# A change to a kernel

A Trainium2 kernel in raw Bass. Each change is traced through the code before it is run; then its result is given, and at the end why.

## The inputs

From the reference program:

~~~python
kernel_name = 'mk_xattn_seq_d1_seqx_r2_432b35'
~~~

The reference program's inputs, by name, type and shape:

~~~text
x: float32 [16, 256, 512]
ctx_1024: float32 [16, 256, 512]
fside_BxSx2_0: float32 [16, 256, 2]
fside_BxS2x2_0: float32 [16, 256, 2]
mask_BxS2_bf1: bool [16, 256]
L0_xattn_q_norm_g: float32 [512]
L0_xattn_q_norm_b: float32 [512]
L0_xattn_kv_norm_g: float32 [512]
L0_xattn_kv_norm_b: float32 [512]
L0_xattn_in_proj_w: float32 [1536, 512]
L0_xattn_in_proj_b: float32 [1536]
L0_xattn_out_proj_w: float32 [512, 512]
L0_xattn_out_proj_b: float32 [512]
L0_xattn_spatial_scale: float32 [16]
L0_xattn_spatial_offset: float32 [16]
L0_xattn_mlp_norm_g: float32 [512]
L0_xattn_mlp_norm_b: float32 [512]
L0_xattn_mlp_w1: float32 [2048, 512]
L0_xattn_mlp_b1: float32 [2048]
L0_xattn_mlp_w2: float32 [512, 2048]
L0_xattn_mlp_b2: float32 [512]
~~~

## The kernel

This version passes the check below. Parts that the changes do not touch are left out, as marked.

~~~python
import itertools
from contextlib import ExitStack
import concourse.bass as bass
from concourse import mybir
F32 = mybir.dt.float32
F16 = mybir.dt.float16
BF16 = mybir.dt.bfloat16
U8 = mybir.dt.uint8
ALU = mybir.AluOpType
ACT = mybir.ActivationFunctionType
AX = mybir.AxisListType
P = 128
# ... lines 13 to 23 left out
        self.engine, self.reached = engine, {}
    def wait_ge(self, sem, value):
        if value > self.reached.get(id(sem), 0):
            self.reached[id(sem)] = value
            self.engine.wait_ge(sem, value)
def due(slot, first, every, count):
    k, rest = divmod(slot - first, every)
    return (k,) if rest == 0 and 0 <= k < count else ()
def build_block(nc, x, ctx, tok_xy, q_xy, mask, w_qkv, w_o, w_1, w_2, cols, b_o, b_2, sp_scale, sp_offset, out, w2_dram):
    B, L, D = x.shape
    T = ctx.shape[1]
    H = sp_scale.shape[1]
    HD = D // H
    FF = w_1.shape[1]
    KT = D // P
    LC, TC = L // P, T // P
    HG, HPG = H // 4, 4
    MT = FF // P
# ... lines 42 to 47 left out
    with es:
        ARENA, ARENA_END = 16512, 229344
        at, top = {}, [ARENA]
        def sb(name, shape, dt, off=None):
            size = mybir.dt.size(dt)
            for n in shape[1:]:
                size *= n
            if off is None:
                off = top[0]
                top[0] += (size + 31) // 32 * 32
                assert top[0] <= ARENA_END, (name, top[0])
            at[name] = off
            return nc.alloc_sbuf_tensor_at(name, shape, dt, offset=off)
        SOFT_RING, NAT_RING, PT_RING, STACK_RING, DIST_RING, X1_RING, U_RING, HID_RING, W2_RING = 6, 4, 6, 2, 2, 6, 2, 2, 3
        CH, XT_RING, C_STAGES = 4, 3, 3
        cols_sb = sb("cols", [P, cols.shape[1]], F32)
# ... lines 64 to 71 left out
        neg_max = sb("neg_max", [P, SOFT_RING, LC], F32)
        shift = sb("shift", [P, 6], F32)
        row_sum = sb("row_sum", [P, SOFT_RING, LC], F32)
# ... lines 75 to 82 stand in the diff
        norm = sb("norm", [P, 13], F32)
        inv = sb("inv", [P, 13], F32)
        gain = sb("gain", [P, 3, KT], F32)
        gain_1 = sb("gain_1", [P, 4, KT], F32)
        b_scale = sb("b_scale", [P, 2], F32)
        factor = sb("factor", [P, 5], F32)
        up_scale = sb("up_scale", [P, 4], F32)
        w_2_scale = sb("w_2_scale", [P, 4], F32)
# ... lines 91 to 97 stand in the diff
        b_o_sb = sb("b_o", [P, D], F32)
        b_2_sb = sb("b_2", [P, D], F32)
        w_sec = [sb(f"w_{n}", [P, 2, KT, D], F16) for n in "qkvo"]
        w_1_sb = sb("w_1", [P, 2, KT, FF], F16)
        w_2_sb = sb("w_2", [P, W2_RING, 2, D], F16)
        raw = sb("raw", [P, 4, D], F32)
        x1_n = sb("x1_n", [P, D], F32)
        x_nat = sb("x_nat", [P, 2, 2, D], F16)
# ... lines 106 to 111 left out
        v_parts = sb("v_parts", [P, 2, TC, 2, D], F16)
        pT_whole = sb("pT_whole", [P, PT_RING, TC, L], F32, at["pT"])
        v_whole = sb("v_whole", [P, 2, TC, D], F32, at["v_parts"])
        dist = sb("dist", [P, DIST_RING, LC, T], F32)
        attnT = sb("attnT", [P, 2, 2, HG, L], F16)
        x1 = sb("x1", [P, X1_RING, D], F32)
        h_nat = sb("h_nat", [P, 2, 2, D], F16)
        tok_rows = sb("tok_rows", [P, 2, T], F32, at["h_nat"])
        hT = sb("hT", [P, 2, 2, 2 * KT, P], F16)
        u = sb("u", [P, U_RING, CH, L], F32)
# ... lines 122 to 129 stand in the diff
        row_q = sb("row_q", [P, P], F32, at["h_nat"] + 2 * D * 2)
        rows_1 = sb("rows_1", [P, D], F32, at["x1"] + (KT + 1) * D * 4)
        bias_v = sb("bias_v", [P, KT, P], F32, at["x1"] + KT * D * 4)
        mask_u8 = sb("mask_u8", [B, T], U8, at["x1"] + (KT + 1) * D * 4)
        cols_sq = sb("cols_sq", [P, cols.shape[1]], F32, at["x1"] + (KT + 1) * D * 4 + T)
        mask_row = sb("mask_row", [B, T], F16, at["x1"] + (KT + 1) * D * 4 + 2 * T)
        def bank(name):
            return es.enter_context(nc.psum_tensor(name, [P, 512], F32))
# ... lines 138 to 141 left out
        ps_up = [bank("ps_up0"), bank("ps_up1")]
        ps_down = [bank("ps_down0"), bank("ps_down1")]
        def sem(name):
            return es.enter_context(nc.semaphore(name))
        def sems(name, count):
            return [sem(f"{name}{i}") for i in range(count)]
        DMA = 16
        G_Q, B_Q, G_KV, B_KV, B_IN, G_M, B_M, B_1 = 0, 4, 8, 12, 16, 28, 32, 36
        SEC_Q, SEC_K, SEC_V, SEC_O = range(4)
        ITEM, GROUP, BATCH = 1, HPG, H
        W1, W2 = range(2)
        N_CHUNKS = MT // CH
# ... lines 154 to 163 left out
        N_STEPS = B * MT
        FIRST_SLOT, LAST_SLOT = -32, DOWN + N_STEPS + 4
        s_cols, s_small, s_bo, s_b2, s_mask, s_id = [sem(n) for n in ("s_cols", "s_small", "s_bo", "s_b2", "s_mask", "s_id")]
        s_raw, s_st, s_ag, s_ve, s_rs, s_ap = sems("s_raw", 4), sem("s_st"), sem("s_ag"), sem("s_ve"), sem("s_rs"), sem("s_ap")
        s_xhi, s_xlo, s_xt = sem("s_xhi"), sem("s_xlo"), sems("s_xt", 4)
        s_qk, s_qkhi, s_qklo, s_stack = sem("s_qk"), sem("s_qkhi"), sem("s_qklo"), sems("s_stack", STACK_RING)
        s_v, s_vhi, s_vlo = sem("s_v"), sem("s_vhi"), sem("s_vlo")
        s_xy, s_sq, s_d2, s_dist, s_mrow = sem("s_xy"), sem("s_sq"), sem("s_d2"), sem("s_dist"), sem("s_mrow")
        s_bias, s_score, s_max, s_exp, s_one, s_inv, s_phi, s_plo = [
            sem(n) for n in ("s_bias", "s_score", "s_max", "s_exp", "s_one", "s_inv", "s_phi", "s_plo")]
        s_pnorm, s_turn, s_whole = sem("s_pnorm"), sem("s_turn"), sem("s_whole")
        s_pt, s_pv, s_ahi, s_alo = sems("s_pt", PT_RING), sem("s_pv"), sem("s_ahi"), sem("s_alo")
        s_res, s_xbo, s_o, s_x1, s_xb2 = sems("s_res", X1_RING), sem("s_xbo"), sem("s_o"), sem("s_x1"), sem("s_xb2")
        s_hst, s_hag, s_hve, s_hrs, s_hap = [sem(n) for n in ("s_hst", "s_hag", "s_hve", "s_hrs", "s_hap")]
        s_hhi, s_hlo, s_ht = sem("s_hhi"), sem("s_hlo"), sems("s_ht", 2)
        s_m1, s_u, s_gelu, s_hidhi, s_hidlo, s_m2, s_out = [
# ... lines 180 to 187 stand in the diff
        s_gram, s_spread, s_top = sem("s_gram"), sem("s_spread"), sem("s_top")
# ... lines 189 to 202 stand in the diff
        def p_unit(G):
            return 1.0 if G < FIRST_HG else 1.0 / P_SCALE
        def n_hi(w, k):
# ... lines 206 to 212 left out
        def n_qk(G, which):
            return 2 * G + which + 1
        def n_stack(G):
# ... lines 216 to 222 stand in the diff
            return (s_vhi, n_half(b, tt)) if b < 2 else (s_vlo, n_half(b, tt) - FIRST_TILES)
        vo_uses = []
        for slot in range(FIRST_SLOT, LAST_SLOT):
# ... lines 226 to 236 left out
        x_rows = x.rearrange("b (c p) d -> (b c) p d", p=P)
        c_rows = ctx.rearrange("b (c p) d -> (b c) p d", p=P)
        out_rows = out.rearrange("b (c p) d -> (b c) p d", p=P)
# ... lines 240 to 249 stand in the diff
        mask_kept = stack[97:97 + B, 0, 0, 0, :]
        def row_of(sec):
            return row_q if sec == SEC_Q else row_kv
# ... lines 253 to 260 left out
        def at_tile(slot, steady, *early):
            for b, slots in enumerate(early):
                yield from ((b, n) for n in range(4) if slot == slots[n])
            for n in range(4):
                for b in due(slot, steady[n] + BATCH * len(early), BATCH, B - len(early)):
                    yield b + len(early), n
        def at_pair(slot, steady, *early):
            for b, slots in enumerate(early):
                yield from ((b, which) for which in range(2) if slot == slots[which])
            for which in range(2):
                for b in due(slot, steady[which] + BATCH * len(early), BATCH, B - len(early)):
                    yield b + len(early), which
# ... lines 273 to 285 left out
        def qk_bias(G, which):
            sec = SEC_Q if which else SEC_K
            return bias_qkv[:, sec * KT + G % HG:sec * KT + G % HG + 1]
        def w_src(sec):
            src = w_o if sec == SEC_O else w_qkv[:, sec * D:(sec + 1) * D]
            return src.rearrange("(k p) n -> p k n", p=P)
        def c_half(n, half_of):
            if n < N_CHUNKS:
                rows = w_1[2 * half_of * P:(2 * half_of + 2) * P, n * D:(n + 1) * D]
            else:
                m = KT * (n - N_CHUNKS) + 2 * half_of
                rows = w_2[m * P:(m + 2) * P, :]
# ... lines 298 to 305 stand in the diff
            return w_2_sb[:, s % W2_RING, :, :].bitcast(F32).rearrange("p w n -> p (w n)")
        def sync_program(engine):
            e, gate = engine, Gate(engine)
# ... lines 309 to 311 left out
            def load_coordinates(b):
                gate.wait_ge(s_sq, 4 * b)
                gate.wait_ge(s_ht[0], DMA * (b - 2))
                e.dma_start(tok_rows[:], tok_xy[b:b + 1].to_broadcast([P, 2, T])).then_inc(s_xy, DMA)
# ... lines 316 to 345 left out
            def h_turn(b, tt):
                gate.wait_ge(s_hlo, n_half(b, tt))
                gate.wait_ge(s_m1, MT * (b - 1))
                gate.wait_ge(s_wlo, n_piece(2 * N_CHUNKS - 3, KT - 1))
# ... lines 350 to 356 stand in the diff
                gate.wait_ge(s_store[ring], DMA * (t // X1_RING))
                e.dma_start(x1[:, ring, :], x_rows[t]).then_inc(s_res[ring], DMA)
            def load_w2(s):
                ring = s % W2_RING
                gate.wait_ge(s_w2st[ring], DMA * ((MT - 1 - ring) // W2_RING + 1))
                gate.wait_ge(s_m2, s - W2_RING + 1)
                e.dma_start(w2_stage(s), w2_dram[s % MT]).then_inc(s_w2[ring], DMA)
            def store_out(t):
                gate.wait_ge(s_out, t + 1)
                e.dma_start(out_rows[t], x1[:, t % X1_RING, :]).then_inc(s_store[t % X1_RING], DMA)
            def load_weight(sec):
                e.dma_start(w_stage[sec][:], w_src(sec)).then_inc(s_w[sec - SEC_V], DMA)
            def load_quarters(sec):
                for k in range(KT):
                    e.dma_start(w_stage[sec][:, k, :], w_src(sec)[:, k, :]).then_inc((s_wk if sec == SEC_K else s_wq)[k], DMA)
            def load_chunk(n, half_of):
                if n >= C_STAGES:
                    gate.wait_ge(s_wlo, n_piece(n - C_STAGES, 2 * half_of + 1))
                    gate.wait_ge(s_brow, 3 + min(n - C_STAGES + 1, N_CHUNKS))
                dst = c_stage[n % C_STAGES][:, 2 * half_of:2 * half_of + 2, :]
                e.dma_start(dst, c_half(n, half_of)).then_inc(s_wc[n % C_STAGES][half_of], DMA)
            def store_w2(s):
                gate.wait_ge(s_wlo, n_piece(N_CHUNKS, s))
                e.dma_start(w2_dram[s], w2_stage(s)).then_inc(s_w2st[s % W2_RING], DMA)
            def load_small():
                e.dma_start(scale_neg[:], sp_scale.to_broadcast([P, H])).then_inc(s_small, DMA)
                e.dma_start(offset_sb[:], sp_offset.to_broadcast([P, H])).then_inc(s_small, DMA)
# ... lines 384 to 386 left out
            def load_out_bias():
                e.dma_start(b_o_sb[:], b_o.to_broadcast([P, D])).then_inc(s_bo, DMA)
            def load_mlp_bias():
                e.dma_start(b_2_sb[:], b_2.to_broadcast([P, D])).then_inc(s_b2, DMA)
# ... lines 391 to 436 left out
        def tensor_program(engine):
            e, gate = engine, Gate(engine)
            def weight_bias(sec):
                gate.wait_ge(s_cols, DMA)
                b_ln = B_Q if sec == SEC_Q else B_KV
                if sec == SEC_V:
                    gate.wait_ge(s_row, ROW_Q)
                for k in range(KT):
                    if sec == SEC_V:
                        gate.wait_ge(s_w[0], DMA)
                    else:
                        gate.wait_ge((s_wk if sec == SEC_K else s_wq)[k], DMA)
                    for q in range(KT):
                        mm = e.matmul(ps_bias[sec][32 * q:32 * q + 1, 0:P], cols_sb[:, b_ln + k:b_ln + k + 1], w_stage[sec][:, k, q * P:(q + 1) * P],
                                      start=(k == 0), stop=(k == KT - 1))
                mm.then_inc(s_brow)
            def turn_bias(sec):
                gate.wait_ge(s_row, AT[sec] + 1)
                gate.wait_ge(s_id, ID_EYE)
                e.transpose(bias_turned(ps_bias[sec], 1), row_of(sec)[0:ROWS, :], ident[0:ROWS, 0:ROWS]).then_inc(s_bturn)
            def turn_bias_1():
                gate.wait_ge(s_row, ROW_1)
                for c in range(N_CHUNKS):
                    mm = e.transpose(bias_turned(ps_bias_1, c), rows_1[0:ROWS, c * P:(c + 1) * P], ident[0:ROWS, 0:ROWS])
                mm.then_inc(s_bturn)
            def w1_bias(c, k):
                gate.wait_ge(s_wc[c % C_STAGES][k // 2], n_staged(c))
                for q in range(KT):
                    mm = e.matmul(ps_bias_1[32 * q:32 * q + 1, c * P:(c + 1) * P], cols_sb[:, B_M + k:B_M + k + 1], staged(c, k)[:, q * P:(q + 1) * P],
                                  start=(k == 0), stop=(k == KT - 1))
                if k == KT - 1:
                    mm.then_inc(s_brow)
            def value_bias_out():
                gate.wait_ge(s_bcol, BIAS_V)
                gate.wait_ge(s_w[1], DMA)
                for k in range(KT):
                    mm = e.matmul(ps_pv[:], bias_v[:, k, :], w_stage[SEC_O][:, k, :], start=(k == 0), stop=(k == KT - 1))
                mm.then_inc(s_brow_o)
            def column_totals():
                gate.wait_ge(s_colsum, 1)
                gate.wait_ge(s_id, ID_ONES)
# ... lines 478 to 520 stand in the diff
                    b, hg = divmod(G, HG)
                    for which, sec in ((0, SEC_K), (1, SEC_Q)):
                        for tt in range(LC):
                            gate.wait_ge(s_xt[2 * which + tt], DMA * (b + 1))
                        gate.wait_ge(s_qklo, n_qk(G, which) - 1)
                        gate.wait_ge(s_wlo, AT[sec] + 1)
                        for k in range(KT):
                            for wp, xp in PASSES:
                                last = (k, wp, xp) == (KT - 1,) + PASSES[-1]
                                mm = e.matmul(ps_qk[:, which * L:(which + 1) * L], w_sec[sec][:, wp, k, hg * P:(hg + 1) * P],
                                              xT_of(b, which)[:, :, xp * KT + k, :], start=(k, wp, xp) == (0, 0, 0), stop=last)
                                if last:
                                    mm.then_inc(s_qk)
                                yield
            def vo_project():
                for use in vo_uses:
                    kind, b, tt = use
                    if kind == "v":
                        gate.wait_ge(s_xt[tt], DMA * (b + 1))
                        gate.wait_ge(s_wlo, AT[SEC_V] + 1)
                    else:
                        gate.wait_ge(s_alo, 4 * b + 4)
                        gate.wait_ge(s_wlo, AT[SEC_O] + 1)
                    gate.wait_ge(*vo_empty(use))
                    for k in range(KT):
                        for xp, wp in PASSES:
                            first, last = (k, xp, wp) == (0, 0, 0), (k, xp, wp) == (KT - 1,) + PASSES[-1]
                            if kind == "v":
                                mm = e.matmul(ps_vo[:], xT_of(b, 0)[:, tt, xp * KT + k, :],
                                              w_sec[SEC_V][:, wp, k, :], start=first, stop=last)
                            else:
                                mm = e.matmul(ps_vo[:], attnT[:, b % 2, xp, k, tt * P:(tt + 1) * P],
                                              w_sec[SEC_O][:, wp, k, :], start=first, stop=last)
                            if last:
                                mm.then_inc(s_v if kind == "v" else s_o)
                            yield
            def scores(i):
# ... lines 558 to 561 left out
                for lc in range(LC):
                    mm = e.matmul(ps_s[:, lc * T:(lc + 1) * T], stack[0:97, ring, j, query, lc * P:(lc + 1) * P],
                                  stack[0:97, ring, j, 1 - query, :], start=True, stop=True)
                mm.then_inc(s_score)
            def turn(i):
# ... lines 567 to 570 left out
                for tc in range(TC):
                    for lc in range(LC):
                        at_col = tc * L + lc * P
                        mm = e.transpose(ps_down[i % 2][:, at_col:at_col + P], soft[:, ring, lc, tc * P:(tc + 1) * P], ident[:])
                mm.then_inc(s_turn)
            def attend_whole(G):
# ... lines 577 to 581 left out
                for tc in range(TC):
                    for j in range(HPG):
                        h = hg * HPG + j
                        mm = e.matmul(ps_pv[32 * j:32 * j + 32, 0:L], v_whole[:, b, tc, h * HD:(h + 1) * HD],
                                      pT_whole[:, (4 * G + j) % PT_RING, tc, :], start=(tc == 0), stop=(tc == TC - 1))
                mm.then_inc(s_pv)
            def attend(G):
# ... lines 589 to 594 left out
                for n, (tc, pp, vp) in enumerate(rounds):
                    for j in range(HPG):
                        h = hg * HPG + j
                        mm = e.matmul(ps_pv[32 * j:32 * j + 32, 0:L], v_parts[:, b % 2, tc, vp, h * HD:(h + 1) * HD],
                                      pT[:, (4 * G + j) % PT_RING, pp * LC * TC + tc:(pp + 1) * LC * TC:TC, :],
                                      start=(n == 0), stop=(n == len(rounds) - 1))
                mm.then_inc(s_pv)
            def mlp_up(s):
                b, m = divmod(s, MT)
                for tt in range(LC):
                    gate.wait_ge(s_ht[tt], DMA * (b + 1))
                gate.wait_ge(s_wlo, n_piece(N_CHUNKS - 1, KT - 1))
                gate.wait_ge(s_u, s - 1)
                gate.wait_ge(s_n2, N_W)
                gate.wait_ge(s_bcol, BIAS_1)
                for k in range(KT):
                    for wp, xp in PASSES:
                        mm = e.matmul(ps_up[s % 2][:, 0:L], w_1_sb[:, wp, k, m * P:(m + 1) * P], hT[:, b % 2, :, xp * KT + k, :],
                                      start=(k, wp, xp) == (0, 0, 0), stop=(k, wp, xp) == (KT - 1,) + PASSES[-1])
                mm.then_inc(s_m1)
            def mlp_down(s):
                b, m = divmod(s, MT)
                chunk, i = divmod(s, CH)
# ... lines 618 to 624 stand in the diff
                    for hp, wp in PASSES:
                        mm = e.matmul(ps_down[tt][:], hid[:, chunk % HID_RING, i, hp, tt * P:(tt + 1) * P], w_2_sb[:, s % W2_RING, wp, :],
                                      start=(m == 0 and (hp, wp) == PASSES[0]), stop=(m == MT - 1 and (hp, wp) == PASSES[-1]))
                mm.then_inc(s_m2)
            def clear_rows():
                e.matmul(ps_bias_1[:], w_sec[SEC_K][:, HI, 0, 0:P], w_sec[SEC_K][:, HI, 0, :], start=True, stop=True)
# ... lines 631 to 634 left out
            def keep_busy(bank, count):
                gate.wait_ge(s_wlo, AT[SEC_K] + 1)
                for _ in range(count):
                    e.matmul(bank[:], w_sec[SEC_K][:, HI, 0, 0:P], w_sec[SEC_K][:, HI, 0, :], start=True, stop=True)
            STEPS = KT * len(PASSES)
            SLOT_STEPS = 14
            VO_FILL = 6
            qk, vo, vo_ready = qk_project(), vo_project(), 0
            for slot in range(FIRST_SLOT, LAST_SLOT + 1):
# ... lines 644 to 646 left out
                for at_slot, count in ((-30, 1), (-28, 1), (-8, 8), (-6, 6)):
                    if slot == at_slot:
# ... lines 649 to 651 left out
                for i in due(slot, 3, ITEM, FIRST):
                    turn(i)
                for sec, at_slot in ((SEC_K, -31), (SEC_Q, -29), (SEC_V, -3)):
                    if slot == at_slot:
# ... lines 656 to 660 left out
                for s in due(slot, UP, ITEM, N_STEPS):
                    mlp_up(s)
                for which in range(2):
                    for G in due(slot, QK_PROJ + 2 * which, GROUP, N_HG):
                        for _ in range(STEPS):
                            next(qk)
# ... lines 667 to 673 stand in the diff
                if slot == -6:
                    turn_bias(SEC_Q)
                if slot == 1:
# ... lines 677 to 686 stand in the diff
                    vo_ready += STEPS * len(due(slot, V_PROJ[tt], BATCH, B))
                    vo_ready += STEPS * len(due(slot, O_PROJ[tt], BATCH, B))
                vo_done = min(VO_FILL, vo_ready)
                for _ in range(vo_done):
                    next(vo)
                vo_ready -= vo_done
                for G in due(slot, 8, GROUP, FIRST_HG):
                    attend_whole(G)
                for G in due(slot, 9 + GROUP * FIRST_HG, GROUP, N_HG - FIRST_HG):
                    attend(FIRST_HG + G)
                for i in due(slot, UP, ITEM, N_ITEMS - 1 - UP):
# ... lines 698 to 704 stand in the diff
                    keep_busy(ps_down[slot % 2], max(0, SLOT_STEPS - taken))
                for s in due(slot, DOWN, ITEM, N_STEPS):
                    mlp_down(s)
        def scalar_program(engine):
            e, gate = engine, Gate(engine)
# ... lines 710 to 727 stand in the diff
                    gate.wait_ge(s_bturn, ROW_K)
                e.activation(row_of(sec)[0:ROWS, :], bias_rows(ps_bias[sec]), ACT.Copy).then_inc(s_row)
            def bias_rows_1():
                gate.wait_ge(s_brow, 3 + N_CHUNKS)
                gate.wait_ge(s_mkept, DMA)
                gate.wait_ge(s_colsum, 1)
                e.activation(rows_1[0:ROWS, :], ps_bias_1[0:ROWS, :], ACT.Copy).then_inc(s_row)
            def weight_hi(sec, pieces):
                gate.wait_ge(s_gs, GAINED_Q if sec == SEC_Q else GS[AT[sec]])
                for k in pieces:
                    scale = factor[:, 2:3] if sec == SEC_O else gain[:, sec, k:k + 1]
                    e.activation(w_sec[sec][:, HI, k, :], w_stage[sec][:, k, :], ACT.Copy, scale=scale).then_inc(s_whi)
            def w1_hi(c, k):
                gate.wait_ge(s_gs, GS[AT_W1 + c])
                gate.wait_ge(s_wlo, 2)
                gate.wait_ge(s_brow, 2)
                e.activation(w_1_sb[:, HI, k, c * D:(c + 1) * D], staged(c, k), ACT.Copy, scale=gain_1[:, c, k:k + 1]).then_inc(s_whi)
            def w2_hi(s):
                c, m = divmod(s, CH)
                gate.wait_ge(s_gs, GS[AT_W2 + c])
                gate.wait_ge(s_w2st[s % W2_RING], DMA * (s // W2_RING))
                e.activation(w_2_sb[:, s % W2_RING, HI, :], staged(N_CHUNKS + c, m), ACT.Copy, scale=w_2_scale[:, c:c + 1]).then_inc(s_whi)
# ... lines 750 to 765 left out
            def exps(i):
# ... lines 767 to 769 left out
                for lc in range(LC):
                    gate.wait_ge(s_max, 2 * i + lc + 1)
                    e.activation(soft[:, ring, lc, :], soft[:, ring, lc, :], ACT.Exp, scale=-1.0, bias=neg_max[:, ring, lc:lc + 1],
                                 accum_out=row_sum[:, ring, lc:lc + 1]).then_inc(s_exp)
# ... lines 774 to 801 left out
            def up_out(s):
# ... lines 803 to 808 left out
                e.activation(u[:, chunk % U_RING, i, :], ps_up[s % 2][:, 0:L], ACT.Identity, scale=up_scale[:, chunk % N_CHUNKS:chunk % N_CHUNKS + 1],
                             bias=bias_1[:, s % MT:s % MT + 1]).then_inc(s_u)
            def mlp_gelu(chunk):
                gate.wait_ge(s_u, CH * (chunk + 1))
                tile = u[:, chunk % U_RING, :, :]
                e.activation(tile, tile, ACT.Gelu).then_inc(s_gelu)
            for slot in range(FIRST_SLOT, LAST_SLOT + 1):
# ... lines 816 to 828 left out
                for i in due(slot, 0, ITEM, N_ITEMS):
# ... lines 830 to 837 left out
                for s in due(slot, UP, ITEM, N_STEPS):
# ... lines 839 to 842 left out
                for sec, at_slot in ((SEC_K, -24), (SEC_Q, -24), (SEC_V, 0)):
                    if slot == at_slot:
                        bias_row(sec)
                if slot == 17:
                    bias_rows_1()
                for sec, at_slot in ((SEC_K, -25), (SEC_Q, -20), (SEC_V, -3)):
                    if slot == at_slot:
# ... lines 850 to 863 stand in the diff
                    for b in after_first(slot, -1 + c, 7 + c):
                        dist_square(b, c)
                for step in due(slot, 2, ITEM, MT):
                    w1_hi(*divmod(step, KT))
                for s in due(slot, 18, ITEM, MT):
                    w2_hi(s)
                for chunk in due(slot, UP + CH - 1, CH, B * N_CHUNKS):
# ... lines 871 to 873 left out
        def vector_program(engine):
            e, gate = engine, Gate(engine)
            def column_sums():
                gate.wait_ge(s_colsq, 1)
                e.tensor_reduce(sums[:, 0:13], cols_sq[:].rearrange("p (s k) -> p s k", k=KT), AX.X, ALU.add).then_inc(s_colsum)
            def mix_columns():
                gate.wait_ge(s_tot, 1)
                for n, (g, shift) in enumerate(((2, 3), (0, 1), (7, 8))):
                    e.scalar_tensor_tensor(out=mix[:, n:n + 1], in0=ps_tot[:, shift:shift + 1], scalar=1.0 / D, in1=sums[:, g:g + 1],
                                           op0=ALU.mult, op1=ALU.add).then_inc(s_mix)
# ... lines 884 to 900 stand in the diff
                    gate.wait_ge(s_mix, 4)
                    e.tensor_scalar(mine, square, bias_d[:, bias:bias + 1], TINY, ALU.add, ALU.max).then_inc(s_n2)
                else:
                    e.tensor_scalar(mine, square, TINY, None, ALU.max).then_inc(s_n2)
            def gains(w):
                gate.wait_ge(s_pow, w + 1)
# ... lines 907 to 909 left out
                if w < AT[SEC_O]:
                    sec = {AT[s]: s for s in (SEC_K, SEC_Q, SEC_V)}[w]
                    g = G_Q if sec == SEC_Q else G_KV
                    e.tensor_scalar(gain[:, sec, :], cols_sb[:, g:g + KT], my_inv, W_SCALE, ALU.mult, ALU.mult).then_inc(s_gs)
                    if sec != SEC_V:
                        e.tensor_scalar(b_scale[:, sec:sec + 1], my_inv, A_SCALE, None, ALU.mult).then_inc(s_gs)
                elif w == AT[SEC_O]:
                    e.tensor_scalar(factor[:, 2:3], my_inv, W_SCALE_WIDE, None, ALU.mult).then_inc(s_gs)
                    e.scalar_tensor_tensor(out=factor[:, 3:4], in0=mine, scalar=1.0 / (A_SCALE * W_SCALE_WIDE),
                                           in1=norm[:, AT[SEC_V]:AT[SEC_V] + 1], op0=ALU.mult, op1=ALU.mult).then_inc(s_gs)
                elif w < AT_W2:
                    c = w - AT_W1
                    e.tensor_scalar(gain_1[:, c, :], cols_sb[:, G_M:G_M + KT], my_inv, W_SCALE_WIDE, ALU.mult, ALU.mult).then_inc(s_gs)
                    if c == N_CHUNKS - 1:
                        e.tensor_scalar(up_scale[:], norm[:, AT_W1:AT_W2], 1.0 / (H_SCALE * W_SCALE_WIDE), None, ALU.mult).then_inc(s_gs)
                else:
                    c = w - AT_W2
                    e.tensor_scalar(w_2_scale[:, c:c + 1], my_inv, W_SCALE_WIDE, None, ALU.mult).then_inc(s_gs)
            def score_factors():
                key, query = slice(AT[SEC_K], AT[SEC_K] + 1), slice(AT[SEC_Q], AT[SEC_Q] + 1)
                e.scalar_tensor_tensor(out=factor[:, 0:1], in0=norm[:, query], scalar=-SCORE_SCALE / A_SCALE ** 2,
                                       in1=norm[:, key], op0=ALU.mult, op1=ALU.mult).then_inc(s_gs)
                e.scalar_tensor_tensor(out=factor[:, 1:2], in0=inv[:, query], scalar=A_SCALE ** 2 / SCORE_SCALE,
                                       in1=inv[:, key], op0=ALU.mult, op1=ALU.mult).then_inc(s_gs)
            def hidden_norm():
                e.tensor_tensor(hid_norm[:, 0, :], norm[:, AT_W2:N_W], norm[:, AT_W1:AT_W2], ALU.mult).then_inc(s_n2)
                gate.wait_ge(s_n2, N_W + 1)
                e.tensor_tensor(hid_norm[:, 1, :], hid_norm[:, 0, :], hid_norm[:, 0, :], ALU.mult).then_inc(s_n2)
                gate.wait_ge(s_n2, N_W + 2)
                e.tensor_reduce(norm2[:, N_W:N_W + 1], hid_norm[:, 1, :], AX.X, ALU.add).then_inc(s_n2)
                gate.wait_ge(s_n2, N_W + 3)
                e.tensor_scalar(norm2[:, N_W:N_W + 1], norm2[:, N_W:N_W + 1], TINY, None, ALU.max).then_inc(s_n2)
            def hidden_scales():
                gate.wait_ge(s_pow, N_W + 1)
                e.reciprocal(inv[:, N_W:N_W + 1], norm[:, N_W:N_W + 1]).then_inc(s_invw)
                gate.wait_ge(s_invw, N_W + 1)
                e.tensor_scalar(hid_scale[:], norm[:, AT_W2:N_W], inv[:, N_W:N_W + 1], A_SCALE, ALU.mult, ALU.mult).then_inc(s_gs)
                e.tensor_scalar(factor[:, 4:5], norm[:, N_W:N_W + 1], 1.0 / (A_SCALE * W_SCALE_WIDE), None, ALU.mult).then_inc(s_gs)
            def small_negate():
                gate.wait_ge(s_small, 3 * DMA)
                e.tensor_scalar(q_neg[:], q_neg[:], -1.0, None, ALU.mult).then_inc(s_cst)
            def small_scale():
                gate.wait_ge(s_gs, GS[AT[SEC_Q]])
                e.tensor_scalar(scale_neg[:], scale_neg[:], factor[:, 1:2], -1.0, ALU.mult, ALU.mult).then_inc(s_cst)
                e.tensor_scalar(offset_sb[:], offset_sb[:], factor[:, 1:2], None, ALU.mult).then_inc(s_cst)
            def bias_column(sec):
                part = slice(sec * KT, (sec + 1) * KT)
                gate.wait_ge(s_bturn, AT[sec] + 1)
                e.tensor_tensor(bias_qkv[:, part], bias_columns(ps_bias[sec], 1), cols_sb[:, B_IN + sec * KT:B_IN + (sec + 1) * KT], ALU.add).then_inc(s_bcol)
                gate.wait_ge(s_bcol, 2 * AT[sec] + 1)
                gate.wait_ge(s_gs, GAINED_Q if sec == SEC_Q else GS[AT[sec]])
# ... lines 961 to 967 stand in the diff
                gate.wait_ge(s_tv, 1)
                e.tensor_copy(bias_v[:], bias_qkv[:, part].rearrange("p (k o) -> p k o", o=1).to_broadcast([P, KT, P])).then_inc(s_bcol)
            def bias_out():
# ... lines 971 to 973 left out
            def bias1_columns():
                gate.wait_ge(s_bturn, ROW_1)
                turned = ps_bias_1[:].rearrange("p (m r) -> p m r", m=MT)[:, :, 0]
                e.tensor_tensor(bias_1[:], turned, cols_sb[:, B_1:B_1 + MT], ALU.add).then_inc(s_bcol)
            def weight_lo(sec, pieces):
                for k in pieces:
                    gate.wait_ge(s_whi, n_hi(AT[sec], k))
                    scale = factor[:, 2:3] if sec == SEC_O else gain[:, sec, k:k + 1]
                    sub = e.scalar_tensor_tensor(out=w_sec[sec][:, LO, k, :], in0=w_stage[sec][:, k, :], scalar=scale,
# ... lines 983 to 985 left out
            def w1_lo(c, k):
                gate.wait_ge(s_whi, n_hi(AT_W1 + c, k))
# ... lines 988 to 990 left out
                e.scalar_tensor_tensor(out=w_1_sb[:, LO, k, c * D:(c + 1) * D], in0=staged(c, k), scalar=gain_1[:, c, k:k + 1],
                                       in1=w_1_sb[:, HI, k, c * D:(c + 1) * D], op0=ALU.mult, op1=ALU.subtract).then_inc(s_wlo)
            def w2_lo(s):
                c, m = divmod(s, CH)
                gate.wait_ge(s_whi, n_hi(AT_W2, s))
# ... lines 996 to 1060 left out
            def add_residual(b, tt):
# ... lines 1062 to 1065 left out
                gate.wait_ge(s_gs, GS[AT[SEC_O]])
                e.scalar_tensor_tensor(out=tile, in0=ps_vo[:], scalar=factor[:, 3:4], in1=tile, op0=ALU.mult, op1=ALU.add).then_inc(s_x1)
            def h_stats(b, tt):
# ... lines 1069 to 1071 left out
                e.bn_stats(stats[:, 4 + tt, :], x1[:, t % X1_RING, :]).then_inc(s_hst)
# ... lines 1073 to 1079 left out
            def hid_lo(chunk):
                gate.wait_ge(s_hidhi, chunk + 1)
                e.scalar_tensor_tensor(out=hid[:, chunk % HID_RING, :, LO, :], in0=u[:, chunk % U_RING, :, :], scalar=hid_scale[:, chunk % N_CHUNKS:chunk % N_CHUNKS + 1],
                                       in1=hid[:, chunk % HID_RING, :, HI, :], op0=ALU.mult, op1=ALU.subtract).then_inc(s_hidlo)
            def mlp_out(t):
                tile = x1[:, t % X1_RING, :]
                gate.wait_ge(s_m2, MT * (t // 2 + 1))
                gate.wait_ge(s_xb2, t + 1)
                e.scalar_tensor_tensor(out=tile, in0=ps_down[t % 2][:], scalar=factor[:, 4:5], in1=tile, op0=ALU.mult, op1=ALU.add).then_inc(s_out)
            for slot in range(FIRST_SLOT, LAST_SLOT + 1):
                if slot == -31:
                    column_sums()
                for i in due(slot, 0, ITEM, N_ITEMS):
# ... lines 1093 to 1112 stand in the diff
                        gains(w)
                if slot == 31:
                    hidden_norm()
# ... lines 1116 to 1119 left out
                if slot == -21:
                    bias_column(SEC_K)
                if slot == -5:
                    bias_column(SEC_Q)
# ... lines 1124 to 1176 left out
        def gpsimd_program(engine):
            e, gate = engine, Gate(engine)
            def norm_root(w):
                gate.wait_ge(s_n2, w + 1 if w < N_W else N_W + 4)
                gate.wait_ge(s_id, ID_HALF)
                e.tensor_tensor(norm[:, w:w + 1], norm2[:, w:w + 1], half[:, 0, 0:1], ALU.pow).then_inc(s_pow)
# ... lines 1183 to 1195 left out
            def h_apply(b, tt):
# ... lines 1197 to 1200 left out
                e.tensor_scalar(x1_n[:], x1[:, t % X1_RING, :], shift[:, 4 + tt:5 + tt], rstd[:, 4 + tt:5 + tt], ALU.add, ALU.mult).then_inc(s_hap)
# ... lines 1202 to 1206 left out
                    gate.wait_ge(s_xt[n - 2], DMA * (b + 1))
                e.tensor_scalar(x_nat[:, n % 2, HI, :], raw[:, n, :], 1.0, 1.0, ALU.mult, ALU.mult).then_inc(s_xhi)
            def h_hi(b, tt):
# ... lines 1210 to 1216 stand in the diff
                d = dist[:, b % DIST_RING, :, :]
                e.tensor_tensor(d, d, sq[:], ALU.add).then_inc(s_d2)
            def p_normalise(i):
# ... lines 1220 to 1232 left out
            def bias_tile(i):
# ... lines 1234 to 1237 left out
                gate.wait_ge(s_cst, 3)
                e.tensor_scalar(soft[:, i % SOFT_RING, :, :], dist[:, b % DIST_RING, :, :], scale_neg[:, h:h + 1], offset_sb[:, h:h + 1],
                                ALU.mult, ALU.add).then_inc(s_bias)
            def hid_hi(chunk):
                gate.wait_ge(s_gelu, chunk + 1)
                gate.wait_ge(s_m2, CH * (chunk - HID_RING + 1))
                gate.wait_ge(s_gs, GS_ALL)
                gate.wait_ge(s_wlo, n_piece(2 * N_CHUNKS - 1, KT - 1))
# ... lines 1246 to 1308 left out
        block = es.enter_context(nc.Block())
# ... lines 1310 to 1314 left out
def kernel(**inputs):
# ... lines 1316 to 1320 left out
    B, L, D = x.shape
# ... lines 1322 to 1346 left out
    x1 = nc.dram_tensor("x1_scratch", (B * L // P, P, D), F32).ap()
    build_block(nc, *aps, out, x1)
    return run_bass_kernel_spmd(nc, [arrays], core_ids=[0]).results[0]["out_0"]
~~~

## The check

Each version is built for the chip and then run in the instruction-level simulator with its race detector on. The run must end, and the outputs must be finite and agree with the reference within bounds. A version can fail by a data race, a semaphore race, a deadlock, NaN or inf, wrong values, a read of memory that it has not written, or a refusal by the build. The simulator fills memory that was never written with NaN and refuses most reads of bytes that still belong to an earlier tile. The race detector takes semaphore waits and drains, with what follows from them, as order. Queue order serves between TensorE's matmuls and transposes, except in the row-tile case below; on another engine it does not order a compute instruction's write after an earlier compute instruction's read, whatever the distance. It also counts as data races, when nothing orders them, two engines on one PSUM bank and 32-partition quadrant, reads included; two matmuls from different row tiles of one tiling mode into one bank and quadrant; and two Pool instructions in which different Q7 cores both read or both write the same 16 partitions, the cores being counted from each operand's start partition. A wait on an engine's compute instruction covers its earlier compute instructions. Most reads of SBUF or PSUM bytes last written under another tensor's name are refused, padding included.

## Change 1, to the kernel above

~~~diff
--- before.py
+++ after.py
@@ -75,8 +75,7 @@
         row_one = sb("row_one", [P, SOFT_RING, LC], F32)
         row_inv = sb("row_inv", [P, SOFT_RING, LC], F32)
         sums = sb("sums", [P, 17], F32)
-        ssq = sb("ssq", [P, 8], F32)
-        w_ssq = sb("w_ssq", [P, 2, KT], F32)
+        ssq = sb("ssq", [P, 12], F32)
         mix = sb("mix", [P, 3], F32)
         bias_d = sb("bias_d", [P, 9], F32)
         norm2 = sb("norm2", [P, 13], F32)
@@ -91,7 +90,7 @@
         hid_norm = sb("hid_norm", [P, 2, 4], F32)
         hid_scale = sb("hid_scale", [P, 4], F32)
         one = sb("one", [P, 1], F32)
-        mix_top = sb("mix_top", [P, 1], F32)
+        mix_top = sb("mix_top", [P, 3], F32)
         ident = sb("ident", [P, P], F32)
         bias_qkv = sb("bias_qkv", [P, 3 * KT], F32)
         bias_1 = sb("bias_1", [P, MT], F32)
@@ -122,8 +121,7 @@
         hid = sb("hid", [P, HID_RING, CH, 2, L], F16)
         w_stage = [sb(f"w_stage{i}", [P, KT, D], F32, at["w_1"] + i * KT * D * 4) for i in range(4)]
         c_stage = [sb(f"c_stage{i}", [P, KT, D], F32, off) for i, off in enumerate((at["u"], at["hid"], at["hT"]))]
-        square_out = sb("square_out", [P, KT * D], F32, at["x1"])
-        diag_out = sb("diag_out", [P, P], F32, at["h_nat"] + 2 * D * 2)
+        diag_out = sb("diag_out", [P, P], F32)
         mask_f32 = sb("mask_f32", [B, T], F32, at["x1"] + (KT + 1) * D * 4 + 4 * T)
         sq = sb("sq", [P, LC, T], F32, at["x1_n"])
         row_kv = sb("row_kv", [P, P], F32, at["x1"] + KT * D * 4)
@@ -180,8 +178,8 @@
             sem(n) for n in ("s_m1", "s_u", "s_gelu", "s_hidhi", "s_hidlo", "s_m2", "s_out")]
         s_w2, s_store = sems("s_w2_", W2_RING), sems("s_store", X1_RING)
         s_w, s_wk, s_wq, s_wc = sems("s_w", 2), sems("s_wk", KT), sems("s_wq", KT), [sems(f"s_wc{i}_", 2) for i in range(C_STAGES)]
-        s_colsq, s_colsum, s_wsq, s_tot, s_mix, s_n2, s_pow, s_gs, s_cst = [
-            sem(n) for n in ("s_colsq", "s_colsum", "s_wsq", "s_tot", "s_mix", "s_n2", "s_pow", "s_gs", "s_cst")]
+        s_colsq, s_colsum, s_tot, s_mix, s_n2, s_pow, s_gs, s_cst = [
+            sem(n) for n in ("s_colsq", "s_colsum", "s_tot", "s_mix", "s_n2", "s_pow", "s_gs", "s_cst")]
         s_whi, s_wlo, s_w2st, s_invw, s_wh = sem("s_whi"), sem("s_wlo"), sems("s_w2st", W2_RING), sem("s_invw"), sem("s_wh")
         s_mkept, s_tv, s_brow, s_bcol, s_brow_o, s_bo_all = sem("s_mkept"), sem("s_tv"), sem("s_brow"), sem("s_bcol"), sem("s_brow_o"), sem("s_bo_all")
         s_row, s_bturn = sem("s_row"), sem("s_bturn")
@@ -189,14 +187,15 @@
         ID_ONES, ID_HALF, ID_FILL, ID_STACK, ID_EYE = 1, 3, 4, 6, 8
         AT = {SEC_K: 0, SEC_Q: 1, SEC_V: 2, SEC_O: 3}
         N_W, AT_W1, AT_W2 = 12, 4, 8
-        WSQ = (KT, 2 * KT, 2 * KT + 1, 2 * KT + 2)
         BIAS_K, BIAS_Q, BIAS_V, BIAS_1 = 2, 4, 5, 6
         GS = list(itertools.accumulate((2, 4, 1, 2) + (1, 1, 1, 2) + (1, 1, 1, 1)))
         GS_ALL = GS[-1] + 2
         GAINED_Q = GS[0] + 2
-        TOTAL = (-30, -28, -4, -2) + tuple(range(0, 32, 4))
-        NORM = (-28, -25, -3, -1) + tuple(range(1, 33, 4))
-        GAIN = (-27, -24, -3, 0) + tuple(range(2, 34, 4))
+        GRAM = (-31, -29, -6, -2, -2) + tuple(range(2, 28, 4))
+        DIAGONAL = (-29, -26, -6, -1, -1) + tuple(range(3, 29, 4))
+        TOTAL = (-30, -28, -4, -1, -1) + tuple(range(4, 32, 4))
+        NORM = (-28, -25, -3, 0, 0) + tuple(range(5, 33, 4))
+        GAIN = (-27, -24, -3, 1, 1) + tuple(range(6, 34, 4))
         ROW_K, ROW_Q, ROW_V, ROW_1 = 1, 2, 3, 4
         def n_piece(n, k):
             return 4 + KT * n + k + 1
@@ -216,7 +215,6 @@
             return DMA * (HPG * (G // STACK_RING + 1) + G // HG + 1)
         def n_pt(i):
             return DMA * (i // PT_RING - (FIRST - 1 - i % PT_RING) // PT_RING)
-        GRAM = -2
         QK_PROJ = -7
         V_PROJ, O_PROJ, H_APPLY = (0, 4), (23, 25), (25, 27)
         def v_ready(b, tt):
@@ -240,10 +238,11 @@
         ps_bias = {SEC_K: ps_down[0], SEC_Q: ps_down[1], SEC_V: ps_pv}
         ROWS = 32 * (KT - 1) + 1
         ps_bias_1, ps_tot = ps_up[1], ps_up[0]
-        MIX = {0: 0, 1: 1, 2: 0}
+        MIX = {0: 0, 1: 1, 2: 0, 4: 2, 5: 2, 6: 2, 7: 2}
         BIASED = (0, 1, 2, 4, 5, 6, 7)
-        gram_of = ps_tot[:, P:2 * P]
-        spread_of = ps_tot[:, 2 * P:3 * P]
+        spread_of = ps_up[1][:, 0:3 * P]
+        def gram_of(w):
+            return (ps_up[1] if w == AT[SEC_O] else ps_tot)[:, P:2 * P]
         def of_tensor(w):
             return slice(13 + w, 14 + w)
         fill = attnT[:, 0, HI, 0:2, :]
@@ -298,8 +297,11 @@
             return rows.rearrange("(k p) n -> p k n", p=P)
         def staged(n, k):
             return c_stage[n % C_STAGES][:, k, :]
-        def upper_halves(n, k):
-            return staged(n, k).bitcast(BF16).rearrange("p (n two) -> p n two", two=2)[:, :, 1]
+        def whole_of(w, k):
+            sec = {AT[s]: s for s in range(4)}.get(w)
+            return staged(w - AT_W1, k) if sec is None else w_stage[sec][:, k, :]
+        def upper_halves(w, k):
+            return whole_of(w, k).bitcast(BF16).rearrange("p (n two) -> p n two", two=2)[:, :, 1]
         def n_staged(n):
             return DMA * (n // C_STAGES + 1)
         def w2_stage(s):
@@ -350,7 +352,6 @@
                 e.dma_start_transpose(hT[:, b % 2, tt, :, :], h_nat[:, tt, :, :].rearrange("p w d -> p (w d)")).then_inc(s_ht[tt], DMA)
             def load_residual(t):
                 ring = t % X1_RING
-                gate.wait_ge(s_wsq, WSQ[3])
                 gate.wait_ge(s_brow_o, 1)
                 if t >= KT:
                     gate.wait_ge(s_bturn, ROW_1)
@@ -478,43 +479,38 @@
                 e.matmul(ps_tot[:, 0:13], one[:].to_broadcast([P, P]), sums[:, 0:13], start=True, stop=True).then_inc(s_tot)
             def total(w):
                 gate.wait_ge(s_mix, 4)
-                if w >= 2:
-                    gate.wait_ge(s_top, 1)
-                gate.wait_ge(s_n2, w)
-                if AT_W1 <= w < AT_W2:
-                    gate.wait_ge(s_top, 1)
-                    factors = mix_top[:].to_broadcast([P, P])
-                else:
-                    factors = (mix[:, MIX[w]:MIX[w] + 1] if w in MIX else one[:]).to_broadcast([P, P])
-                if w in (AT[SEC_V], AT[SEC_O]):
-                    gate.wait_ge(s_wsq, WSQ[w])
-                    squares = sums[:, of_tensor(w)]
-                elif w < AT_W1:
-                    gate.wait_ge(s_wsq, WSQ[w])
-                    squares = w_ssq[:, w, :]
-                else:
-                    gate.wait_ge(s_wh, w - AT_W1 + 1)
-                    squares = ssq[:, w - AT_W1:w - AT_W1 + 1]
-                parts = squares.shape[-1]
-                for k in range(parts):
-                    mm = e.matmul(ps_tot[:, of_tensor(w)], factors, squares[:, k:k + 1], start=(k == 0), stop=(k == parts - 1))
-                mm.then_inc(s_tot)
+                gate.wait_ge(s_top, 1)
+                gate.wait_ge(s_n2, AT[SEC_O] if w == AT_W1 else w)
+                gate.wait_ge(s_wh, w + 1 if w != AT[SEC_O] else w + 2)
+                factors = (mix_top[:, MIX[w]:MIX[w] + 1] if w in MIX else one[:]).to_broadcast([P, P])
+                e.matmul(ps_tot[:, of_tensor(w)], factors, ssq[:, w:w + 1], start=True, stop=True).then_inc(s_tot)
             def mix_spread():
                 gate.wait_ge(s_mix, 4)
                 gate.wait_ge(s_id, ID_EYE)
-                gate.wait_ge(s_n2, 2)
-                e.matmul(spread_of, mix[:, 2:3].to_broadcast([P, P]), ident[:], start=True, stop=True).then_inc(s_spread)
-            def gram(n):
-                for half_of in range(2):
-                    gate.wait_ge(s_wc[n % C_STAGES][half_of], n_staged(n))
-                gate.wait_ge(s_top, 1)
-                gate.wait_ge(s_n2, AT_W1 + n)
-                gate.wait_ge(s_wh, n)
+                for n in range(3):
+                    mm = e.matmul(spread_of[:, n * P:(n + 1) * P], mix[:, n:n + 1].to_broadcast([P, P]), ident[:], start=True, stop=True)
+                mm.then_inc(s_spread)
+            def landed(w, k):
+                if w < 2:
+                    gate.wait_ge((s_wk if w == AT[SEC_K] else s_wq)[k], DMA)
+                elif w < AT_W1:
+                    gate.wait_ge(s_w[w - 2], DMA)
+                else:
+                    gate.wait_ge(s_wc[(w - AT_W1) % C_STAGES][k // 2], n_staged(w - AT_W1))
+            def gram(w):
+                if w == AT[SEC_O]:
+                    gate.wait_ge(s_top, 1)
+                elif w == AT_W1:
+                    gate.wait_ge(s_n2, w - 1)
+                else:
+                    gate.wait_ge(s_n2, w)
+                    gate.wait_ge(s_wh, w)
                 for k in range(KT):
-                    rows = upper_halves(n, k)
+                    landed(w, k)
+                    rows = upper_halves(w, k)
                     for q in range(KT):
                         block = rows[:, q * P:(q + 1) * P]
-                        mm = e.matmul(gram_of, block, block, start=(k == 0 and q == 0), stop=(k == KT - 1 and q == KT - 1))
+                        mm = e.matmul(gram_of(w), block, block, start=(k == 0 and q == 0), stop=(k == KT - 1 and q == KT - 1))
                 mm.then_inc(s_gram)
             def qk_project():
                 for G in range(N_HG):
@@ -618,7 +614,7 @@
                 gate.wait_ge(s_hidlo, chunk + 1)
                 gate.wait_ge(s_w2[s % W2_RING], DMA * (s // W2_RING + 1))
                 gate.wait_ge(s_whole, FIRST)
-                gate.wait_ge(s_wh, 2 * N_CHUNKS)
+                gate.wait_ge(s_wh, N_W)
                 for tt in range(LC):
                     if m == 0:
                         gate.wait_ge(s_out, 2 * (b - 1) + tt + 1)
@@ -667,7 +663,7 @@
                 for w in range(N_W):
                     if slot == TOTAL[w]:
                         total(w)
-                if slot == -9:
+                if slot == -32:
                     mix_spread()
                 if slot == -8:
                     turn_bias(SEC_K)
@@ -677,10 +673,9 @@
                     turn_bias(SEC_V)
                 if slot == 18:
                     turn_bias_1()
-                if slot == GRAM + 1:
-                    gram(0)
-                for n in due(slot, GRAM + CH, CH, 2 * N_CHUNKS - 1):
-                    gram(n + 1)
+                for w in range(N_W):
+                    if slot == GRAM[w]:
+                        gram(w)
                 for step in due(slot, 1, ITEM, MT):
                     w1_bias(*divmod(step, CH))
                 for tt in range(2):
@@ -698,7 +693,7 @@
                     scores(UP + 1 + i)
                 if 0 <= slot < DOWN:
                     taken = 1 + (2 if due(slot, 3, ITEM, FIRST) else 0) + (5 if due(slot, 8, GROUP, FIRST_HG) else 0) + (6 if slot % 2 else 0) + (6 if slot >= UP else 0)
-                    taken += vo_done + (1 if due(slot, 1, ITEM, MT) else 0) + (5 if due(slot, GRAM, CH, 2 * N_CHUNKS) else 0)
+                    taken += vo_done + (1 if due(slot, 1, ITEM, MT) else 0) + (5 if slot in GRAM else 0)
                     taken += 16 if slot == 4 else 0
                     gate.wait_ge(s_bcol, BIAS_Q)
                     gate.wait_ge(s_whole, min(slot - 3, FIRST))
@@ -710,18 +705,6 @@
             def columns_square():
                 gate.wait_ge(s_cols, DMA)
                 e.activation(cols_sq[:], cols_sb[:], ACT.Square).then_inc(s_colsq)
-            def quarter_squares(sec):
-                for k in range(KT):
-                    gate.wait_ge((s_wk if sec == SEC_K else s_wq)[k], DMA)
-                    gate.wait_ge(s_wsq, KT * AT[sec] - KT + k + 1)
-                    e.activation(square_out[:, k * D:(k + 1) * D], w_stage[sec][:, k, :], ACT.Square,
-                                 accum_out=w_ssq[:, AT[sec], k:k + 1]).then_inc(s_wsq)
-            def weight_square(sec):
-                w = AT[sec]
-                gate.wait_ge(s_w[sec - SEC_V], DMA)
-                gate.wait_ge(s_wsq, WSQ[w - 1])
-                e.activation(square_out[:], w_stage[sec][:].rearrange("p k n -> p (k n)"), ACT.Square,
-                             accum_out=sums[:, of_tensor(w)]).then_inc(s_wsq)
             def bias_row(sec):
                 gate.wait_ge(s_brow, AT[sec] + 1)
                 if sec == SEC_V:
@@ -850,14 +833,8 @@
                         weight_hi(sec, range(KT))
                 for half_of in due(slot, 1, ITEM, 2):
                     weight_hi(SEC_O, range(2 * half_of, 2 * half_of + 2))
-                for sec, at_slot in ((SEC_K, -31), (SEC_Q, -30)):
-                    if slot == at_slot:
-                        quarter_squares(sec)
                 if slot == -6:
                     dist_sqrt(0)
-                for sec, at_slot in ((SEC_V, -6), (SEC_O, -4)):
-                    if slot == at_slot:
-                        weight_square(sec)
                 for c in range(2):
                     if slot == -22:
                         dist_square(0, c)
@@ -884,17 +861,15 @@
                 e.tensor_scalar(bias_d[:], ps_tot[:, 4:13], 1.0 / D, None, ALU.mult).then_inc(s_mix)
             def mix_largest():
                 gate.wait_ge(s_spread, 1)
-                e.tensor_reduce(mix_top[:], spread_of, AX.X, ALU.max).then_inc(s_top)
-            def diagonal(n):
-                gate.wait_ge(s_gram, n + 1)
-                gate.wait_ge(s_tot, AT_W1 + n + 1)
+                e.tensor_reduce(mix_top[:], spread_of.rearrange("p (n q) -> p n q", n=3), AX.X, ALU.max).then_inc(s_top)
+            def diagonal(w):
+                gate.wait_ge(s_gram, w + 1)
                 gate.wait_ge(s_id, ID_EYE)
-                gate.wait_ge(s_bturn, ROW_Q)
-                gate.wait_ge(s_wh, n)
-                e.scalar_tensor_tensor(out=diag_out[:], in0=gram_of, scalar=1.0, in1=ident[:], op0=ALU.mult, op1=ALU.mult,
-                                       accum_out=ssq[:, n:n + 1]).then_inc(s_wh)
+                gate.wait_ge(s_wh, w)
+                e.scalar_tensor_tensor(out=diag_out[:], in0=gram_of(w), scalar=1.0, in1=ident[:], op0=ALU.mult, op1=ALU.mult,
+                                       accum_out=ssq[:, w:w + 1]).then_inc(s_wh)
             def square_norm(w):
-                gate.wait_ge(s_tot, w + 2)
+                gate.wait_ge(s_tot, w + 3 if w == AT[SEC_O] else w + 2)
                 mine, square = norm2[:, w:w + 1], ps_tot[:, of_tensor(w)]
                 if w in BIASED:
                     bias = {AT[s]: s for s in (SEC_K, SEC_Q, SEC_V)}.get(w, 5 + w - AT_W1)
@@ -961,7 +936,6 @@
                 e.tensor_scalar(bias_qkv[:, part], bias_qkv[:, part], b_scale[:, sec:sec + 1], None, ALU.mult).then_inc(s_bcol)
             def bias_v_spread():
                 gate.wait_ge(s_bturn, ROW_V)
-                gate.wait_ge(s_wsq, WSQ[3])
                 part = slice(SEC_V * KT, (SEC_V + 1) * KT)
                 e.tensor_tensor(bias_qkv[:, part], bias_columns(ps_bias[SEC_V], 1), cols_sb[:, B_IN + SEC_V * KT:B_IN + (SEC_V + 1) * KT],
                                 ALU.add).then_inc(s_tv)
@@ -1093,20 +1067,18 @@
                     score_max(i)
                 for k in due(slot, 2, 2, N_ITEMS // 2):
                     inverse(k)
-                for b, n in at_tile(slot, (-30, -29, -17, -17), (-30, -30, -28, -28), (1, 2, 4, 4), (9, 10, 15, 15)):
+                for b, n in at_tile(slot, (-30, -29, -17, -17), (-30, -30, -28, -27), (1, 2, 4, 4), (9, 10, 15, 15)):
                     norm_stats(b, n)
                     norm_aggregate(b, n)
-                for b, which in at_pair(slot, (-29, -17), (-30, -28), (2, 4), (10, 15)):
+                for b, which in at_pair(slot, (-29, -17), (-30, -27), (2, 4), (10, 15)):
                     norm_eps(b, which)
                 if slot == -30:
                     mix_columns()
-                if slot == -8:
+                if slot == -29:
                     mix_largest()
-                if slot == GRAM + 2:
-                    diagonal(0)
-                for n in due(slot, GRAM + 1 + CH, CH, 2 * N_CHUNKS - 1):
-                    diagonal(n + 1)
                 for w in range(N_W):
+                    if slot == DIAGONAL[w]:
+                        diagonal(w)
                     if slot == NORM[w]:
                         square_norm(w)
                     if slot == GAIN[w]:
@@ -1210,7 +1182,7 @@
                 gate.wait_ge(s_hap, n_half(b, tt))
                 gate.wait_ge(s_ht[tt], DMA * b)
                 if tt == 1:
-                    gate.wait_ge(s_wh, 2 * N_CHUNKS)
+                    gate.wait_ge(s_bturn, ROW_Q)
                 e.tensor_scalar(h_nat[:, tt, HI, :], x1_n[:], 1.0, 1.0, ALU.mult, ALU.mult).then_inc(s_hhi)
             def dist_sum(b):
                 gate.wait_ge(s_sq, 4 * b + 4)
~~~

### Trace

1. Hunks in order.
- `ssq` grows to [P,12]; `w_ssq` is removed.
- `mix_top` becomes [P,3].
- `square_out` is removed; `diag_out` gets its own space (512 B, small growth).
- `s_wsq` and `WSQ` are removed.
- New slot tables: GRAM, DIAGONAL, TOTAL, NORM, GAIN. The old scalar GRAM goes.
- `MIX` is extended; `spread_of = ps_up[1][:, 0:384]`; `gram_of(3)` is `ps_up[1][:,128:256]`, the others `ps_tot` (= `ps_up[0]`) columns 128:256.
- `whole_of` and `upper_halves(w,k)` now cover `w_stage`.
- `load_residual` loses its `s_wsq` wait.
- TensorE: `total`, `mix_spread`, `landed` and `gram` are rewritten; `mlp_down` waits `s_wh >= 12`; `mix_spread` moves to slot -32; `gram` follows GRAM; `taken` changes.
- ScalarE: `quarter_squares` and `weight_square` and their calls are removed.
- VectorE: `mix_largest` reduces three blocks; `diagonal(w)` loses its `s_tot` and `s_bturn` waits; `square_norm(3)` waits `w+3`; `bias_v_spread` loses `s_wsq`; norm slots go from -28 to -27; `mix_largest` moves to -29; `diagonal` follows DIAGONAL.
- GpSimd: `h_hi` waits `s_bturn >= ROW_Q` in place of `s_wh`.

2. Table lengths. GRAM has 5 + (2,6,…,26) = 12 entries, DIAGONAL 5 + (3,…,27) = 12, TOTAL 5 + (4,…,28) = 12, NORM 5 + (5,…,29) = 12, GAIN 5 + (6,…,30) = 12. All match `N_W = 12`.

3. Program order in the first slots. On TensorE the printed order within a slot is `total`, `mix_spread`, `turn_bias`, `gram`. The tables give:
- slot -32: `mix_spread`
- slot -31: `gram(0)`
- slot -30: `total(0)`
- slot -29: `gram(1)`
- slot -28: `total(1)`

On VectorE the order within a slot is `mix_columns`, `mix_largest`, then per w `diagonal`, `square_norm`, `gains`:
- slot -31: `column_sums`
- slot -30: `mix_columns`
- slot -29: `mix_largest`, `diagonal(0)`
- slot -28: `square_norm(0)`
- slot -27: `gains(0)`
- slot -26: `diagonal(1)`
- slot -25: `square_norm(1)`

4. Is there a cycle at `mix_spread`? It waits `s_mix >= 4`, raised by `mix_columns`, which waits `s_tot >= 1` from `column_totals`. That matmul must be issued before `mix_spread` in slot -32. The call of `column_totals` is in lines left out, so its position cannot be read. This question stays open.

5. Is there a cycle for w = 0 and w = 1? `gram(0)` waits `s_n2 >= 0`, `s_wh >= 0` and `s_wk[k]`, then raises `s_gram` to 1. `total(0)` waits `s_top >= 1` and `s_wh >= 1`. Both come from VectorE slot -29, which needs `s_spread >= 1` and `s_gram >= 1`, both raised earlier on TensorE. The norm work of VectorE slot -30 waits on lines left out. `gram(1)` waits `s_n2 >= 1`, from `square_norm(0)`, which needs `s_tot >= 2` from `total(0)`, already issued. `total(1)` waits `s_wh >= 2`, from `diagonal(1)`, which needs `s_gram >= 2`. The printed waits resolve in order.

6. Bank `ps_up[0]`, w = 0. `gram(0)` writes columns 128:256 on all 128 partitions. `mix_columns` reads `ps_tot[:, 3]`, `[:,1]`, `[:,8]` and `[:,4:13]`. `mix_spread` precedes `gram(0)` and holds `s_mix >= 4`, so those four reads are finished. `diagonal(0)` reads after `s_gram >= 1`. `total(0)` writes after `s_wh >= 1`. `square_norm(0)` reads after `s_tot >= 2`. `gram(1)` waits `s_n2 >= 1` and `s_wh >= 1`. The dropped `s_tot` wait in `diagonal(1)` is covered, because `total(0)` precedes `gram(1)` on TensorE and `total(1)` waits for `diagonal(1)`. Each bank access has its wait.

7. The pair w = 3, 4. At slot -2, `gram(3)` writes `ps_up[1]` and raises `s_gram` to 4. Then `gram(4)` writes `ps_up[0]` after `s_n2 >= 3`, which is `square_norm(2)`. That instruction follows `diagonal(2)` on VectorE and covers it. At VectorE slot -1, `diagonal(3)` and `diagonal(4)` raise `s_wh` to 4 and 5. `total(3)` waits `s_wh >= 5`, so `diagonal(4)` has left the bank. `total(3)` and `total(4)` raise `s_tot` to 5 and 6. `square_norm(3)` waits for 6, as does `square_norm(4)`, so neither reads during `total(4)`. `gram(5)` waits `s_n2 >= 5`. The counts agree.

8. Middle and last trips. For w = 7: `gram` at slot 10 waits `s_n2 >= 7` (NORM[6] = 9), `diagonal` is at 11, `total` at 12, `square_norm` at 13. For w = 11 the slots are 26, 27, 28, 29, and `s_wh` ends at 12, which matches `mlp_down`. Consecutive `diag_out` writes are chained by `s_wh >= w`.

9. Bank `ps_up[1]`, which is also `ps_bias_1`. New readers are `mix_largest` and `diagonal(3)`. The TensorE writers are `mix_spread`, `gram(3)`, `clear_rows` and `w1_bias`.
- `w1_bias` starts at slot 1, after `total(3)` at slot -1 held `s_wh >= 5`, so `diagonal(3)` is done.
- `gram(3)` starts after `s_top >= 1`.
- `clear_rows` has no wait ahead of its matmul. It reads `w_sec[SEC_K]` HI, so it sits after K is gained, hence after `total(0)` held `s_top`. Its call site is left out. The Trainium skill, "PSUM — Partial Sum Buffer", states that matmuls complete in program order, so only a call between `gram(3)` and `total(3)` would meet `diagonal(3)`.
- If the call lies before slot -2, `gram(3)` overwrites columns 128:256 with finite values. `bias_rows_1` copies rows 0:97, which stay written, and `bias1_columns` takes only `[:, :, 0]` of each group.
- `w1_bias` opens four groups in different quadrants with `start` at k = 0, so stale bits do not matter.

10. New TensorE reads of `w_stage`, which aliases `w_1_sb` at 8 KiB each when D = 512. `w1_hi(c,k)` writes `w_1_sb[:, HI, k]`, which overlays `w_stage[k]`; LO lies in the upper half, beyond the four stages.
- `w1_hi` waits `s_gs >= GS[4+c]`, from `gains(4+c)`. That follows `s_pow`, `square_norm(4)` and `total(4)`, which come after `gram(0..3)`. The overwrite is ordered after the gram reads.
- Writers under the name `w_stage` are the DMAs, and `landed` maps w = 2 to `s_w[0]` (V) and w = 3 to `s_w[1]` (O), as `load_weight` increments them.
- A stride-2 bf16 view was already the operand form for `staged`, and it starts on a 2-byte boundary, which is element-aligned.

11. Removed `s_wsq` waits. The one in `load_residual` guarded `square_out` in `x1` bytes 0 to 8 KiB, which is now gone.
- `load_residual` for t = 4 overlays `bias_v` and `row_kv`, guarded by `s_brow_o` and `s_bturn >= ROW_1`.
- `cols_sq` is read before `s_colsum`, which `bias_rows_1` waits on before that turn.
- The ScalarE waits on `s_wk`, `s_wq` and `s_w` also go. `weight_hi` still waits on gains that follow `gram`, and `gram` waits on the same DMAs.

12. `h_hi`, tt = 1, writes `h_nat[:,1,HI]` over `row_q`. Its last reader is `turn_bias(SEC_Q)`, which raises `s_bturn` to 2 = `ROW_Q`. The new wait matches. `diag_out` no longer lives there.

13. Restaging. `load_chunk(n)` waits `s_wlo >= n_piece(n-3, …)`. Those pieces follow the gains of that chunk, which follow its gram, and `load_chunk`'s second wait, on `s_brow`, covers `w1_bias`, so the stage is free. `gram(7)` at slot 10 needs chunk 3, which needs the pieces of chunk 0. `w1_hi(0,k)` runs at slots 2 to 5 after GAIN[4] = 1, which is in time.

14. Values. For K, Q and V the result of `total(w)` becomes the largest mix times the sum of squares of bf16-truncated weights. The norm enters both as `inv` in the gains and as `norm` in `factor`, so it cancels. `sums[:,13:17]` is no longer written, and the printed readers use only columns 0:13.

15. Forecast. No printed line gives a fault. The open points are the position of `column_totals` relative to `mix_spread` in slot -32, which could deadlock, and the slot of `clear_rows`. The riskiest new access is `gram(3)` with `diagonal(3)` in `ps_up[1]`. It is closed in front by `gate.wait_ge(s_top, 1)` and behind by `s_wh >= w + 2` in `total(3)`. A pass is expected.

Verdict before the run: it passes the check (chance of passing: 62 in 100).

### Result

The version passed the check. It also gave the right result on a Trainium2 chip.

## Why change 1 passed

A near version failed with a data race:

~~~text
PsumBankConflict: PSUM bank conflict (core 0): DVE READ(ps_up0) and the earlier PE WRITE(ps_up0) both use PSUM bank 4, partitions 0-31, and nothing orders them: the earlier instruction is PE instruction #215 and engine DVE is only synchronized with PE instructions through #214.
Prior Instruction I-11943 :  PE Matmult out=[dt.float32@ps_up0_set+17:[[512, 128], [1, 1]]] in=[dt.float32@ssq_64_set+4:[[12, 128], [1, 1]], dt.float32@mix_top_79_set+2:[[3, 128], [0, 128]]] start_tensor_calc=True stop_tensor_calc=True tile_size=(128, 128) tile_position=(0, 0)  update:S[s_tot]++1
[cut]
~~~

From that version to this one:

~~~diff
--- before.py
+++ after.py
@@ -870,5 +870,5 @@
                                        accum_out=ssq[:, w:w + 1]).then_inc(s_wh)
             def square_norm(w):
-                gate.wait_ge(s_tot, w + 2)
+                gate.wait_ge(s_tot, w + 3 if w == AT[SEC_O] else w + 2)
                 mine, square = norm2[:, w:w + 1], ps_tot[:, of_tensor(w)]
                 if w in BIASED:
~~~

The tightest place is bank `ps_up[0]` (`ps_tot`) at slot -1. `TOTAL` has -1 for both w = 3 and w = 4, so TensorE issues `total(3)` and `total(4)` back to back: on `s_n2`, `total(4)` waits only for 3, not for `square_norm(3)`, and its other waits are those `total(3)` already held. `column_totals` raises `s_tot` to 1 and `total(w)` to w + 2, so these two give 5 and 6.

With `gate.wait_ge(s_tot, w + 2)`, `square_norm(3)` reads column 16 at count 5 while `total(4)` may still write column 17. The message shows that write: I-11943, `ps_up0_set+17`, `ssq_64_set+4`, `mix_top_79_set+2`, which fits `of_tensor(4)` and `MIX[4] = 2`. VectorE is synchronized through #214, one short of #215; the reader is cut off in the message, but the one line that differs changes only the wait of `square_norm(3)`. The line `w + 3 if w == AT[SEC_O]` waits for 6. Before the change, `total(w)` waited `s_n2 >= w`, which kept every total behind the previous `square_norm`.

The rule is in the message and in the Trainium skill, "PSUM — Partial Sum Buffer": two engines must not use one bank and quadrant at once, even on different columns; the chip raises an error and reads can return wrong data. The near version on a chip: not run.

The trace in hindsight. The forecast was right. Step 7 decided it: it counted `s_tot` to 5 and 6 and found `square_norm(3)` waiting for 6. Step 15 named `gram(3)` in `ps_up[1]` as riskiest; the run points to `ps_up[0]`.

Step 10 is false on the layout. With four chunks FF is 2048, so `w_1_sb[:, HI, k]` is 4 KiB and `w_1_sb` is 32 KiB, exactly the four stages: one half overlays `w_stage[0]` and `w_stage[1]`, the other `w_stage[2]` and `w_stage[3]`, and LO does not lie beyond them. The ordering still holds, because `w1_lo` waits on `s_whi` from `w1_hi`, which follows `gram(0..3)`. Step 9's list of TensorE writers of `ps_up[1]` is incomplete: `turn_bias_1` and `mlp_up` write that bank too, later in TensorE's program than `total(3)`.

Steps 4 and 9 rested on left-out call sites of `column_totals` and `clear_rows`; the pass settles both for the simulator. Step 10 assumed D = 512. Step 14's cancellation is borne out by the agreeing outputs.

To carry over. When a change drops the wait that held a matmul behind the previous PSUM read, so that two matmuls go back to back into one bank, check that the reader of the first result waits for the count of the second, even though the columns differ.
